# A change to a kernel

A Trainium2 kernel in raw Bass. Each change is traced through the code before it is run; then its result is given, and at the end why.

## The inputs

From the reference program:

~~~python
kernel_name = 'mk_early_fusion_d2_tok_img256_r4_1a2104'
~~~

The reference program's inputs, by name, type and shape:

~~~text
x: float32 [128, 1, 224, 224]
txt: float32 [128, 32, 64]
L0_tok_W: float32 [7, 64]
L0_tok_b: float32 [64]
L0_attn_ln_w: float32 [64]
L0_attn_ln_b: float32 [64]
L0_attn_Wu: float32 [64, 128]
L0_attn_bu: float32 [128]
L0_attn_Wv: float32 [64, 128]
L0_attn_bv: float32 [128]
L0_attn_Wbase: float32 [64, 128]
L0_attn_bbase: float32 [128]
L0_attn_q_w: float32 [1, 128]
L0_attn_q_b: float32 [1, 128]
L0_attn_k_w: float32 [1, 128]
L0_attn_k_b: float32 [1, 128]
L0_attn_w_rel: float32 [2047]
L0_attn_Wo: float32 [128, 64]
L0_attn_bo: float32 [64]
L0_ffn_hl_w: float32 [4, 16, 64]
L0_ffn_hl_b: float32 [4, 16]
L0_ffn_wq: float32 [4, 4, 16, 16]
L0_ffn_wk: float32 [4, 16, 16]
L0_ffn_wv: float32 [4, 16, 16]
L0_ffn_gate_w: float32 [4, 4, 64]
L0_ffn_gate_b: float32 [4, 4]
L0_ffn_ln_g: float32 [16]
L0_ffn_ln_b: float32 [16]
L0_ffn_fc1_w: float32 [16, 16]
L0_ffn_fc1_b: float32 [16]
L0_ffn_fc2_w: float32 [16, 16]
L0_ffn_fc2_b: float32 [16]
L0_ffn_fnorm_g: float32 [16]
L0_ffn_fnorm_b: float32 [16]
L0_ffn_fgate_w: float32 [4, 64]
L1_attn_Wk: float32 [64, 64]
L1_attn_Wv: float32 [64, 64]
L1_attn_Wr: float32 [64, 64]
L1_attn_Wo: float32 [64, 64]
L1_attn_Wk_ffn: float32 [64, 256]
L1_attn_Wv_ffn: float32 [256, 64]
L1_attn_Wr_ffn: float32 [64, 64]
L1_attn_g1: float32 [64]
L1_attn_b1: float32 [64]
L1_attn_g2: float32 [64]
L1_attn_b2: float32 [64]
L1_attn_spatial_decay: float32 [64]
L1_attn_spatial_first: float32 [64]
L1_ffn_Wr: float32 [64, 64]
L1_ffn_br: float32 [64]
L1_ffn_W1: float32 [64, 64, 128]
L1_ffn_b1: float32 [64, 128]
L1_ffn_W2: float32 [64, 128, 64]
L1_ffn_b2: float32 [64, 64]
~~~

## The kernel

This version passes the check below. Parts that the changes do not touch are left out, as marked.

~~~python
from contextlib import ExitStack
import numpy as np
import concourse.bass as bass
from concourse import mybir
F32 = mybir.dt.float32
BF16 = mybir.dt.bfloat16
U32 = mybir.dt.uint32
ALU = mybir.AluOpType
ACT = mybir.ActivationFunctionType
AX_X = mybir.AxisListType.X
ds = bass.ds
B, IMG, TXT, D = 128, 224, 32, 64
GRID = 8
NTOK = GRID * GRID + TXT
P = 128
G = 4
NG = B // G
GC = G * D
FC = (G // 2) * NTOK
# ... lines 20 to 22 left out
NX = 64
SLOT = 128
NBLK = 2 * B * NTOK // SLOT + NX
# ... lines 26 to 35 stand in the diff
    eng.wait_ge(sem, value)
def grouped(eng, n, *stages, unroll=2):
    lmax = max(lag for lag, _ in stages)
    lo = -(-(lmax + 2) // unroll) * unroll
    def step(t, first, last):
        for lag, stage in stages:
            if isinstance(t, int) and not first <= t - lag < last:
                continue
            stage(t - lag, (t - lag) % unroll)
    for t in range(lo):
        step(t, 0, n)
    with eng.Fori(lo // unroll, n // unroll) as turn:
        for u in range(unroll):
            for lag, stage in stages:
                stage(turn * unroll + (u - lag), (u - lag) % unroll)
    for t in range(n, n + lmax):
        step(t, 0, n)
class Link:
    def __init__(self, eng, sem, g, per, at=0):
        self.eng, self.sem, self.base, self.per, self.n = eng, sem, g * per + at, per - at, 0
    def __call__(self, ins):
        self.n += 1
        assert self.n <= self.per
        ins.then_inc(self.sem, 1)
        self.eng.wait_ge(self.sem, self.base + self.n)
def build(nc, t_in, out):
    ctx = ExitStack()
    with ctx:
        def sb(name, shape, dt=F32):
            return ctx.enter_context(nc.sbuf_tensor(name, shape, dt))
        def sem(name):
            return ctx.enter_context(nc.semaphore(name))
        class Arena:
            def __init__(self, tile):
                self.tile, self.at = tile, 0
            def __call__(self, name, shape):
                n = int(np.prod(shape[1:]))
                t = self.tile[0:shape[0], self.at:self.at + n]
                self.at += n
                assert self.at <= self.tile.shape[1], name
                dims = " ".join(f"d{i}" for i in range(len(shape) - 1))
                sizes = {f"d{i}": v for i, v in enumerate(shape[1:])}
                return t if len(shape) == 2 else t.rearrange(f"p ({dims}) -> p {dims}", **sizes)
        PS = ctx.enter_context(nc.psum_tensor("PS", [P, 8, 512], F32))
# ... lines 80 to 82 left out
        H = sb("H", [NTOK, B * D])
        XR = sb("XR", [P, B * D])
        ident = sb("ident", [P, P])
        loads, late_loads, zeroed = [], [], []
        def weight(name, shape, *parts):
            w = sb(name, shape)
            for where, src in parts:
                loads.append((w[where], src))
            return w
# ... lines 92 to 94 left out
        every = slice(None)
# ... lines 96 to 162 left out
        def spread(v, reps, n):
            return bass.AP(v.tensor, v.offset, [[0, reps], [1, n]])
# ... lines 165 to 177 left out
        c_g1, c_b1, c_g2, c_b2, c_w, c_u = (both("c_" + n, t_in["L1_attn_" + n]) for n in
                                            ("g1", "b1", "g2", "b2", "spatial_decay", "spatial_first"))
        c_start = tabs("c_start", [P, FC])
        c_decay = tabs("c_decay", [P, FC])
        d_wr = diagonal("d_wr", t_in["L1_ffn_Wr"])
# ... lines 183 to 192 stand in the diff
        t0, ta, tb, tc, td = (Arena(arena) for _ in range(5))
        ximg = t0("ximg", [RB, 2, G, 2, IMG])
        Y1 = XR[0:RB, :].rearrange("p (c r n) -> p c r n", c=2, r=4)
# ... lines 196 to 199 left out
        ones = sb("ones", [1, P])
        mhalf = sb("mhalf", [P, 16])
        stat = sb("stat", [P, 2, 3, 8])
        rstd = sb("rstd", [P, 2, 8])
        xc = sb("xc", [P, 2, GC])
        sq = sb("sq", [P, 2, GC])
        xn = sb("xn", [P, 2, GC])
        xF = sb("xF", [P, 2, FC])
# ... lines 208 to 272 left out
        w1 = tc("w1", [P, FC])
        w2 = tc("w2", [P, FC])
        w3 = tc("w3", [P, FC])
        w4 = tc("w4", [P, FC])
        sy = tc("sy", [P, FC])
# ... lines 278 to 308 stand in the diff
        img_in = [sem("img_in0"), sem("img_in1")]
        const_set, mask_set = sem("const_set"), sem("mask_set")
        rows_done, rows_kept = sem("rows_done"), sem("rows_kept")
        cols_done, cols_kept = sem("cols_done"), sem("cols_kept")
        wrep_done, gsel_done = sem("wrep_done"), sem("gsel_done")
        tok_done, tok_kept = sem("tok_done"), sem("tok_kept")
        tokT_done, tokT_kept = sem("tokT_done"), sem("tokT_kept")
        hank_done, rope_chain, rope_set = sem("hank_done"), sem("rope_chain"), sem("rope_set")
        ln_chain = sem("ln_chain")
        ln_var, ln_rstd, ln_xn = sem("ln_var"), sem("ln_rstd"), sem("ln_xn")
        ln_xT, ln_xF = sem("ln_xT"), sem("ln_xF")
        a_proj, a_silu = sem("a_proj"), sem("a_silu")
        a_rope, a_kpart, a_ropec = sem("a_rope"), sem("a_kpart"), sem("a_ropec")
        a_qk_done, a_kern, a_kernc = sem("a_qk_done"), sem("a_kern"), sem("a_kernc")
        a_av, a_uo, a_wo_done, a_h = sem("a_av"), sem("a_uo"), sem("a_wo_done"), sem("a_h")
        (b_sx, b_sxF, b_vs, b_vx, b_pad, b_k, b_kk, b_q, b_qk, b_s, b_max, b_sub, b_exp, b_pt, b_ptk, b_av, b_avk, b_bt, b_den, b_o, b_om, b_oT, b_oF, b_gate, b_gd, b_ge, b_gs, b_m1, b_pw1, b_r1, b_hn, b_fxT, b_fxF, b_fc1, b_h1, b_fc2, b_y, b_yT, b_pw2, b_r2, b_fo, b_foT, b_foF, b_fg, b_wd, b_we, b_h, b_chain4, b_chain5) = map(sem, (
            "b_sx b_sxF b_vs b_vx b_pad b_k b_kk b_q b_qk b_s b_max b_sub b_exp b_pt b_ptk b_av b_avk b_bt b_den b_o b_om b_oT b_oF b_gate b_gd b_ge b_gs b_m1 b_pw1 b_r1 b_hn b_fxT b_fxF b_fc1 b_h1 b_fc2 b_y b_yT b_pw2 b_r2 b_fo b_foT b_foF b_fg b_wd b_we b_h b_chain4 b_chain5").split())
        (c_kv, c_kvS, c_chain, c_arg, c_exp, c_sy, c_wod, c_x1, c_x2, c_var2, c_rstd2, c_xn2, c_xT2, c_h2F, c_ff, c_krS, c_kkS, c_r2S, c_vfd, c_fc, c_h, tab_set) = map(sem, (
# ... lines 327 to 334 stand in the diff
        block = ctx.enter_context(nc.Block())
        x_img = t_in["x"].rearrange("(g i) o (c p) w -> g p (i o c) w", i=G, c=2)
        def bank(i, parts, cols):
            return PS[0:parts, i, 0:cols]
        def hgroup(g):
            return H[:, ds(g * GC, GC)]
        def ln_sums(eng, g, u, k):
            c = ln_chain
            c0 = k * NG * 5 + g * 5
            v = hgroup(g).rearrange("p (b d) -> p b d", d=D)
            s = stat[0:NTOK, u, 0, 0:G]
            m = stat[0:NTOK, u, 1, 0:G]
            xcg, sqg = xc[0:NTOK, u, :], sq[0:NTOK, u, :]
            eng.tensor_reduce(s, v, AX_X, ALU.add).then_inc(c, 1)
            eng.wait_ge(c, c0 + 1)
            eng.tensor_scalar(m, s, -1.0 / D, None, ALU.mult).then_inc(c, 1)
            eng.wait_ge(c, c0 + 2)
            eng.tensor_tensor(xcg.rearrange("p (b d) -> p b d", d=D), v,
                              m.unsqueeze(2).broadcast_to([NTOK, G, D]), ALU.add).then_inc(c, 1)
            eng.wait_ge(c, c0 + 3)
            eng.tensor_tensor(sqg, xcg, xcg, ALU.mult).then_inc(c, 1)
            eng.wait_ge(c, c0 + 4)
            eng.tensor_reduce(s, sqg.rearrange("p (b d) -> p b d", d=D), AX_X, ALU.add).then_inc(c, 1)
            eng.wait_ge(c, c0 + 5)
        @block.sync
# ... lines 360 to 366 stand in the diff
                         t_in["txt"].rearrange("b t d -> t b d")).then_inc(txt_in, 16)
            def load_images(g, u):
                wait(sp, rows_done, g - 1)
# ... lines 370 to 393 stand in the diff
                             H[:, c * CH * D:(c + 1) * CH * D].rearrange("p (b d) -> p b d", d=D)).then_inc(out_sem, 16)
            sp.wait_ge(out_sem, 16 * (B // CH))
        @block.tensor
        def _(pe):
# ... lines 398 to 448 left out
            def a_project(g, u):
# ... lines 450 to 459 left out
                for q in range(2):
                    mm = pe.matmul(PS[0:NTOK, V_, q * 256:(q + 1) * 256], xF[:, u, q * NTOK:(q + 1) * NTOK],
                                   a_wv[:, :, :].rearrange("p k e -> p (k e)"), start=False, stop=True,
                                   skip_group_check=True)
# ... lines 464 to 494 left out
            def to_features(src, dst_bank, rows=NTOK):
                for q in range(2):
                    mm = pe.transpose(PS[:, dst_bank, q * NTOK:(q + 1) * NTOK], src[:, q * P:(q + 1) * P],
                                      ident[0:NTOK, 0:NTOK])
                return mm
# ... lines 500 to 655 left out
            def c_transpose2(g, u):
                pe.wait_ge(c_xn2, g + 1)
                wait(pe, c_h2F, g)
                to_features(xn2[:, u, :], T2).then_inc(c_xT2, 1)
# ... lines 660 to 680 left out
            grouped(pe, NG, (1, c_transpose), (3, c_transpose2), (1, c_kvr), (3, c_mix), (2, c_out), (3, c_values))
            pe.wait_ge(c_h, NG)
# ... lines 683 to 721 stand in the diff
                wait(pe, e_h, g - 1)
                for k in range(EB):
                    mm = pe.matmul(PS[:, 2 + u % 2, k * SLOT:(k + 1) * SLOT], wx[0:D + 1, u, k, 0:NHX],
                                   xT[:, u % 2, k * SLOT:(k + 1) * SLOT], start=True, stop=True)
                mm.then_inc(e_up, 1)
            def e_output(g, u):
# ... lines 728 to 736 stand in the diff
        def _(act):
            act.wait_ge(weights_in, 16 * len(loads))
# ... lines 739 to 754 left out
            for k in range(B // 8):
                act.wait_ge(tokT_done, k + 1)
                act.activation(H[0:64, k * 512:(k + 1) * 512], bank(k % 2, 64, 512), ACT.Identity).then_inc(tokT_kept, 1)
            T_, B_, S_, U_, V_ = range(5)
            def a_features(g, u):
                act.wait_ge(ln_xT, g + 1)
                wait(act, a_proj, (g - 1) * 4)
                act.activation(xF[:, u, :], bank(T_, P, FC), ACT.Identity, bias=a_lnb[:, :],
                               scale=a_lnw[:, :]).then_inc(ln_xF, 1)
            def a_silus(g, u):
                wait(act, a_rope, g - 1)
                wait(act, a_uo, g - 1)
                for k, (bk, dst, bias) in enumerate(((B_, Bs, a_bb), (S_, Bw, a_bs), (U_, U, a_bu))):
                    act.wait_ge(a_proj, g * 4 + k + 1)
                    act.activation(dst[:, u, :], bank(bk, P, G * NTOK), ACT.Silu, bias=bias[:, :]).then_inc(a_silu, 1)
# ... lines 770 to 774 left out
            def copy_out(dst, src, **kw):
                return act.activation(dst, src, ACT.Identity, **kw)
# ... lines 777 to 849 left out
            act.wait_ge(tab_set, 3)
            T_, A_, R_, OO, T2, K0, K1, ZZ = range(8)
            def c_features(g, u):
                act.wait_ge(ln_xT, 2 * NG + g + 1)
                wait(act, c_kv, g - 1)
                act.activation(xF[:, u, :], bank(T_, P, FC), ACT.Identity, bias=c_b1[:, :], scale=c_g1[:, :]).then_inc(ln_xF, 1)
# ... lines 856 to 870 left out
            def c_relu2(g, u):
# ... lines 872 to 875 left out
                act.activation(r2S[:, :], PS[0:NTOK, ZZ, 0:GC], ACT.Tanh, scale=0.5).then_inc(c_r2S, 1)
                act.wait_ge(c_krS, g + 1)
                act.activation(kk2[:, :, :], kr[:, :, :], ACT.Square).then_inc(c_kkS, 1)
            grouped(act, NG, (1, c_features), (3, c_features2), (1, c_kvs), (3, c_relu2), (2, c_exps))
            act.wait_ge(c_h, NG)
# ... lines 881 to 908 stand in the diff
            pool.memset(mhalf[:, :], -0.5).then_inc(const_set, 1)
            pool.memset(Vx[:, :, :, :].rearrange("p a b c -> p (a b c)"), 0.0).then_inc(const_set, 1)
# ... lines 911 to 919 left out
            def a_power(g, u):
                pool.wait_ge(ln_var, g + 1)
                wait(pool, ln_xn, g - 1)
                pool.tensor_tensor(rstd[0:NTOK, u, 0:G], stat[0:NTOK, u, 2, 0:G], mhalf[0:NTOK, 0:G],
                                   ALU.pow).then_inc(ln_rstd, 1)
            def a_kparts(g, u):
                pool.wait_ge(a_silu, g * 4 + 2)
                wait(pool, a_rope, g - 1)
                for dst, src, tab in ((ka, Bs, rk[0]), (kb, Bw, rk[1])):
                    pool.tensor_tensor(dst[:, u, :].rearrange("p (b t) -> p b t", b=G),
                                       src[:, u, :].rearrange("p (b t) -> p b t", b=G),
                                       tab[:, :].unsqueeze(1).broadcast_to([P, G, NTOK]), ALU.mult).then_inc(a_kpart, 1)
            grouped(pool, NG, (0, a_power), (1, a_kparts))
            pool.wait_ge(a_h, NG)
            def b_power(g, u):
                pool.wait_ge(ln_var, NG + g + 1)
                wait(pool, ln_xn, NG + g - 1)
                pool.tensor_tensor(rstd[0:NTOK, u, 0:G], stat[0:NTOK, u, 2, 0:G], mhalf[0:NTOK, 0:G],
                                   ALU.pow).then_inc(ln_rstd, 1)
# ... lines 939 to 947 left out
            def b_weigh(g, u):
                pool.wait_ge(b_gs, g + 1)
                wait(pool, b_pw1, g)
                pool.tensor_tensor(M1[:, :].rearrange("p (m d) -> p m d", d=DH),
                                   OT[:, u, :, :].rearrange("p b (m d) -> p (b m) d", d=DH),
                                   gs[:, :].unsqueeze(2).broadcast_to([NTOK, G * NM, DH]), ALU.mult).then_inc(b_m1, 1)
            def b_pow1(g, u):
                pool.wait_ge(b_pw1, g + 1)
                pool.tensor_tensor(hst[:, 3, :], hst[:, 2, :], mhalf[0:NTOK, :], ALU.pow).then_inc(b_r1, 1)
            def b_pow2(g, u):
                pool.wait_ge(b_pw2, g + 1)
                pool.tensor_tensor(hst[:, 3, :], hst[:, 2, :], mhalf[0:NTOK, :], ALU.pow).then_inc(b_r2, 1)
# ... lines 960 to 962 left out
            def c_power(g, u):
                pool.wait_ge(ln_var, 2 * NG + g + 1)
                wait(pool, ln_xn, 2 * NG + g - 1)
                pool.tensor_tensor(rstd[0:NTOK, u, :], stat[0:NTOK, u, 2, :], mhalf[0:NTOK, 0:2 * G],
                                   ALU.pow).then_inc(ln_rstd, 1)
            def c_power2(g, u):
                pool.wait_ge(c_var2, g + 1)
                wait(pool, c_xn2, g - 1)
                pool.tensor_tensor(hst2[:, u, G:2 * G], hst2[:, u, 0:G], mhalf[0:NTOK, 0:G], ALU.pow).then_inc(c_rstd2, 1)
            grouped(pool, NG, (0, c_power), (2, c_power2))
            pool.wait_ge(c_h, NG)
# ... lines 974 to 999 stand in the diff
            n = 0
            for (w, b_), (ws, bs_), (t0, t1, t2) in (((a_qk[0], a_qk[1]), (a_qks[0], a_qks[1]), rq),
# ... lines 1002 to 1019 left out
            dve.wait_ge(tokT_kept, B // 8)
            dve.wait_ge(txt_in, 16)
            K_, O_, W_ = 5, 6, 7
            def a_ln(g, u):
                wait(dve, ln_rstd, g - 1)
                ln_sums(dve, g, u, 0)
                dve.tensor_scalar(stat[0:NTOK, u, 2, 0:G], stat[0:NTOK, u, 0, 0:G], (1 + EPS5) / D,
                                  EPS5 * EPS5, ALU.mult, ALU.add).then_inc(ln_var, 1)
            def a_norm(g, u):
                dve.wait_ge(ln_rstd, g + 1)
                wait(dve, ln_xT, g - 1)
# ... lines 1031 to 1221 left out
            def rows_of(t):
                return t.rearrange("p (b d) -> p b d", d=D)
            def c_ln(g, u):
                wait(dve, ln_rstd, 2 * NG + g - 1)
                ln_sums(dve, g, u, 2)
                s_ = stat[0:NTOK, u, 0, 0:G]
# ... lines 1228 to 1249 left out
            def c_wkv2(g, u):
# ... lines 1251 to 1264 left out
                dve.tensor_tensor(sy[:, :], w3[:, :], w2[:, :], ALU.mult).then_inc(c_sy, 1)
            def c_resid(g, u):
# ... lines 1267 to 1272 left out
                s_, m_ = hst2[:, u, 0:G], hst2[:, u, G:2 * G]
# ... lines 1274 to 1280 left out
                dve.tensor_scalar(s_, s_, 1.0 / D, EPS5, ALU.mult, ALU.add).then_inc(c_var2, 1)
            def c_norm2(g, u):
                dve.wait_ge(c_rstd2, g + 1)
                wait(dve, c_xT2, g - 1)
                dve.tensor_tensor(rows_of(xn2[:, u, :]), rows_of(hc2[:, u, :]),
                                  hst2[:, u, G:2 * G].unsqueeze(2).broadcast_to([NTOK, G, D]), ALU.mult).then_inc(c_xn2, 1)
            def c_end(g, u):
                dve.wait_ge(c_vfd, g + 1)
                link = Link(dve, c_fc, g, 3)
                link(dve.scalar_tensor_tensor(fT2[:, :], r2S[:, :], 1.0, PS[0:NTOK, ZZ, GC:2 * GC], ALU.add, ALU.mult))
                link(dve.scalar_tensor_tensor(fT2[:, :], fT2[:, :], 0.5, X2[:, u, :], ALU.mult, ALU.add))
                link(dve.tensor_tensor(hgroup(g), hgroup(g), fT2[:, :], ALU.add))
# ... lines 1293 to 1374 stand in the diff
                link(dve.tensor_tensor(rows_of(Y2g[:, t]), rows_of(Y2g[:, t]), gate[1], ALU.mult))
                link(dve.tensor_tensor(XR[0:NTOK, t], XR[0:NTOK, t], Y2g[:, t], ALU.add))
                dve.tensor_tensor(H[:, t], H[:, t], XR[0:NTOK, t], ALU.add).then_inc(d_comb, 1)
# ... lines 1378 to 1382 left out
def _constants():
# ... lines 1384 to 1396 left out
        sel[m, r, c] = 1
    half = E_ATT // 2
    inv = (10000.0 ** (-np.arange(half, dtype=np.float32) / np.float32(half))).astype(np.float32)
# ... lines 1400 to 1405 stand in the diff
    }
def kernel(**inputs):
# ... lines 1408 to 1410 left out
    arrays, t_in = {}, {}
# ... lines 1412 to 1414 left out
              "t_fc2_w": ("L0_ffn_fc2_w", (1, 0), (DH, DH)), "t_gate_w": ("L0_ffn_gate_w", (0, 2, 1), (NH, NE * DH, NE))}
    for name, (source, axes, shape) in turned.items():
        inputs[name] = np.ascontiguousarray(np.transpose(inputs[source], axes)).reshape(shape)
# ... lines 1418 to 1425 stand in the diff
        arrays[f"in_{name}_dram"] = a
        t_in[name] = nc.dram_tensor(f"in_{name}_dram", a.shape, mybir.dt.from_np(a.dtype), kind="ExternalInput").ap()
    out = nc.dram_tensor("out_0_dram", (B, NTOK, D), F32, kind="ExternalOutput").ap()
# ... lines 1429 to 1431 left out
~~~

## The check

Each version is built for the chip and then run in the instruction-level simulator with its race detector on. The run must end, and the outputs must be finite and agree with the reference within bounds. A version can fail by a data race, a semaphore race, a deadlock, NaN or inf, wrong values, a read of memory that it has not written, or a refusal by the build. The simulator fills memory that was never written with NaN and refuses most reads of bytes that still belong to an earlier tile. The race detector takes semaphore waits and drains, with what follows from them, as order. Queue order serves between TensorE's matmuls and transposes, except in the row-tile case below; on another engine it does not order a compute instruction's write after an earlier compute instruction's read, whatever the distance. It also counts as data races, when nothing orders them, two engines on one PSUM bank and 32-partition quadrant, reads included; two matmuls from different row tiles of one tiling mode into one bank and quadrant; and two Pool instructions in which different Q7 cores both read or both write the same 16 partitions, the cores being counted from each operand's start partition. A wait on an engine's compute instruction covers its earlier compute instructions. Most reads of SBUF or PSUM bytes last written under another tensor's name are refused, padding included.

## Change 1, to the kernel above

~~~diff
--- before.py
+++ after.py
@@ -26,10 +26,15 @@
 NHX = 128
 EB = 4
 CH = B // 4
+GD = 8
+NR = B // GD
+GDC = GD * D
+ROW = D + 1
+TRASH = 2 * B * NTOK
 NU = G * NH
 E_ATT = 128
 EPS5, EPS8 = 1e-5, 1e-8
-C_LINKS, D_LINKS = 14, 12
+C_LINKS = 14
 def wait(eng, sem, value):
     if isinstance(value, int) and value <= 0:
         return
@@ -183,10 +188,12 @@
         d_br = weight("d_br", [1, G, NX],
                       *[((every, b, every), t_in["L1_ffn_br"].rearrange("(o e) -> o e", o=1)) for b in range(G)])
         d_tri = weight("d_tri", [NTOK, NTOK], ((every, every), t_in["c_tri"][0:NTOK, 0:NTOK]))
-        d_trix = weight("d_trix", [NX, NX], ((every, every), t_in["c_tri"][0:NX, 0:NX]))
-        d_iota = weight("d_iota", [NTOK, NBLK], ((every, every), spread(t_in["c_iota"], NTOK, NBLK)))
+        d_iota = weight("d_iota", [P, NX], ((every, every), spread(t_in["c_iota"], P, NX)))
+        d_step = weight("d_step", [P, 9], ((every, every), t_in["c_step"]))
+        d_tokf = weight("d_tokf", [NTOK, B * 2], ((every, every), t_in["c_tok"]))
+        d_tok = sb("d_tok", [NTOK, NR, GD, 2], U32)
         d_trib = sb("d_trib", [NTOK, NTOK], BF16)
-        d_oneb = sb("d_oneb", [NTOK, 1], BF16)
+        d_oneb = sb("d_oneb", [NTOK, P], BF16)
         onesq = sb("onesq", [P, P])
         cmask = tabs("cmask", [NTOK, NE, NTOK // 2]).bitcast(BF16)
         identb = tabs("identb", [NTOK, NTOK // 2]).bitcast(BF16)
@@ -278,31 +285,43 @@
         fT = tc("fT", [NTOK, GC])
         def bf(name, n):
             return td(name, [NTOK, n // 2]).bitcast(BF16)
-        OH1, OH2, OHs = (bf(n, B * NX) for n in ("OH1", "OH2", "OHs"))
-        OD = td("OD", [NTOK, B * NX])
-        Lg = sb("Lg", [NTOK, 2, G, NX])
-        m8 = sb("m8", [NTOK, 2, G, 8])
-        i8 = sb("i8", [NTOK, 2, G, 8], U32)
+        OH = [bf(f"OH{u}", 2 * GD * NX) for u in range(2)]
+        OHs = [bf(f"OHs{u}", GD * NX) for u in range(2)]
+        dxc = td("dxc", [NTOK, 2, GDC])
+        dsq = td("dsq", [NTOK, GDC])
+        dxn = td("dxn", [NTOK, 2, GDC])
+        dxF = td("dxF", [P, 2, 2 * FC])
+        dst = td("dst", [NTOK, 2, 4, GD])
+        Lg = td("Lg", [NTOK, 2, GD, NX])
+        m8 = td("m8", [NTOK, 2, GD, 8])
+        i8 = td("i8", [NTOK, 2, GD, 8]).bitcast(U32)
+        TI = td("TI", [NTOK, 2, 2, GD])
+        slx = td("slx", [NTOK, GDC])
+        slg = td("slg", [NTOK, GDC])
+        slp = td("slp", [NTOK, 2, GDC])
+        TS_ = td("TS_", [NTOK, 2 * GD])
+        cc, cap, off = (td(n, [P, 2, NX]) for n in ("cc", "cap", "off"))
+        fill, offn, dif, capx, ccx = (td(n, [P, NX]) for n in ("fill", "offn", "dif", "capx", "ccx"))
+        over = td("over", [P, NX, 7])
+        nb = td("nb", [P, 2, NX + 1])
+        tab1, tab2, tabx = (td(n, [P, 2, NX]) for n in ("tab1", "tab2", "tabx"))
+        bex = td("bex", [P, 2])
+        SLu = sb("SLu", [NTOK, 2, 2, GD], U32)
         TV = sb("TV", [NTOK, 2, B])
-        TI = sb("TI", [NTOK, 2, B])
-        TS_ = sb("TS_", [NTOK, 2, B])
-        SLu = sb("SLu", [NTOK, 2, B], U32)
-        cnt = sb("cnt", [NX, 3, B])
-        cs = sb("cs", [NX, 8])
-        cmp = sb("cmp", [NX, NBLK])
-        blk = sb("blk", [1, NBLK])
         blku = sb("blku", [1, NBLK], U32)
+        XG = Arena(XR)("XG", [NTOK, 2, GD, 2, ROW])
         te = Arena(arena)
-        xb = te("xb", [P, 4, EB, D])
-        wx = te("wx", [P, 4, EB, NHX + D])
+        xb = te("xb", [P, 4, EB, ROW])
+        wx = te("wx", [P, 4, EB, NHX + 2 * D])
         xT = te("xT", [D + 1, 2, EB * SLOT])
         hT = te("hT", [P, 2, EB * SLOT])
         yb = te("yb", [P, 2, EB, D])
         Y2g = te("Y2g", [NTOK, B * D])
-        zt = sb("zt", [P, 1024])
+        zt = sb("zt", [P, 16, ROW])
+        ztf = sb("ztf", [P, 16])
         wpack = t_in["t_experts"]
-        XD = nc.dram_tensor("routed_rows", (NBLK * SLOT, D), F32, kind="Internal").ap()
-        YD = nc.dram_tensor("expert_rows", (NBLK * SLOT, D), F32, kind="Internal").ap()
+        XD = nc.dram_tensor("routed_rows", (NBLK * SLOT, ROW), F32, kind="Internal").ap()
+        YD = nc.dram_tensor("expert_rows", (TRASH + P, D), F32, kind="Internal").ap()
         weights_in = sem("weights_in")
         late_in, zeros_set = sem("late_in"), sem("zeros_set")
         txt_in = sem("txt_in")
@@ -327,8 +346,9 @@
             "c_kv c_kvS c_chain c_arg c_exp c_sy c_wod c_x1 c_x2 c_var2 c_rstd2 c_xn2 c_xT2 c_h2F c_ff c_krS c_kkS c_r2S c_vfd c_fc c_h tab_set").split())
         c_tab = sem("c_tab")
         out_sem = sem("out_sem")
-        (d_xr, d_lg, d_lgS, d_m8, d_i8, d_top, d_chain, d_diff, d_exp, d_oh, d_cnt, d_nblk, d_base, d_off, d_rank, d_rankS, d_slots, d_cmp, d_blkp, d_blk, zeros_out, scat, e_ones, e_xT, e_xTs, e_up, e_h, e_down, e_y, e_go, d_go, d_sum, d_comb) = map(sem, (
-            "d_xr d_lg d_lgS d_m8 d_i8 d_top d_chain d_diff d_exp d_oh d_cnt d_nblk d_base d_off d_rank d_rankS d_slots d_cmp d_blkp d_blk zeros_out scat e_ones e_xT e_xTs e_up e_h e_down e_y e_go d_go d_sum d_comb").split())
+        (d_lg, d_lgS, d_m8, d_i8, d_top, d_ohs, d_rank, d_book, d_cell, d_slots, d_rows, d_tokc, d_exp, d_diff, d_fin, d_blkp, d_blk, zt_set, zeros_out, e_ones, e_xT, e_xTs, e_up, e_h, e_down, e_y, go, d_comb) = map(sem, (
+            "d_lg d_lgS d_m8 d_i8 d_top d_ohs d_rank d_book d_cell d_slots d_rows d_tokc d_exp d_diff d_fin d_blkp d_blk zt_set zeros_out e_ones e_xT e_xTs e_up e_h e_down e_y go d_comb").split())
+        scat = [sem(f"scat{u}") for u in range(2)]
         e_in = [sem(f"e_in{u}") for u in range(4)]
         e_st = [sem(f"e_st{u}") for u in range(2)]
         gath = [sem(f"gath{c}") for c in range(4)]
@@ -360,7 +380,7 @@
         def _(sp):
             for dst, src in loads:
                 sp.dma_start(dst, src).then_inc(weights_in, 16)
-            sp.wait_ge(zeros_set, len(zeroed) + 1)
+            sp.wait_ge(zeros_set, len(zeroed))
             for dst, src in late_loads:
                 sp.dma_start(dst, src).then_inc(late_in, 16)
             sp.dma_start(H[GRID * GRID:NTOK, :].rearrange("p (b d) -> p b d", d=D),
@@ -370,24 +390,28 @@
                 sp.dma_start(ximg[:, u, :, :, :].rearrange("p i c w -> p (i c) w"),
                              x_img[ds(g, 1)].rearrange("o p n w -> p (o n) w")).then_inc(img_in[u], 16)
             grouped(sp, NG, (0, load_images))
-            sp.wait_ge(zeros_set, len(zeroed) + 1)
-            xd = XD.rearrange("(n p r) d -> n p (r d)", p=P, r=1024 // D)
+            sp.wait_ge(zt_set, 3)
+            xd = XD.rearrange("(n p r) d -> n p (r d)", p=P, r=16)
             for n in range(xd.shape[0]):
-                sp.dma_start(xd[n], zt[:, :]).then_inc(zeros_out, 16)
+                sp.dma_start(xd[n], zt[:, :, :].rearrange("p r d -> p (r d)")).then_inc(zeros_out, 16)
             def load_blocks(g, u):
-                wait(sp, e_down, g - 3)
+                wait(sp, e_st[u % 2], (g - 2 - u % 2) * 32)
                 sp.dma_start(xb[:, u, :, :], XD[ds(g * (EB * SLOT), EB * SLOT)].rearrange("(k p) d -> p k d", p=P)
                              ).then_inc(e_in[u], 16)
                 for k in range(EB):
                     e = sp.value_load(blku[0:1, ds(g * EB + k, 1)], min_val=0, max_val=NX - 1)
                     sp.dma_start(wx[:, u, k, :], wpack[ds(e, 1)].rearrange("o p w -> p (o w)")).then_inc(e_in[u], 16)
-            def store_blocks(g, u):
-                sp.wait_ge(e_y, g + 1)
-                sp.dma_start(YD[ds(g * (EB * SLOT), EB * SLOT)].rearrange("(k p) d -> p k d", p=P),
-                             yb[:, u % 2, :, :]).then_inc(e_st[u % 2], 16)
-            sp.wait_ge(scat, 16 * 2 * B)
+            for u in range(2):
+                sp.wait_ge(scat[u], 16 * B)
             sp.wait_ge(d_blk, 1)
-            grouped(sp, NBLK // EB, (0, load_blocks), (3, store_blocks), unroll=4)
+            grouped(sp, NBLK // EB, (0, load_blocks), unroll=4)
+            for st in e_st:
+                sp.wait_ge(st, 16 * NBLK // 2)
+            yd = YD[0:TRASH, :].rearrange("(k t b) d -> k t (b d)", k=2, t=NTOK)
+            for c in range(B // CH):
+                for k, dst in enumerate((XR, Y2g)):
+                    sp.dma_start(dst[0:NTOK, c * CH * D:(c + 1) * CH * D],
+                                 yd[k, :, c * CH * D:(c + 1) * CH * D]).then_inc(gath[c], 16)
             for c in range(B // CH):
                 sp.wait_ge(d_comb, c + 1)
                 sp.dma_start(out[c * CH:(c + 1) * CH].rearrange("b t d -> t b d"),
@@ -683,39 +707,43 @@
             def d_transpose(g, u):
                 pe.wait_ge(ln_xn, 3 * NG + g + 1)
                 wait(pe, ln_xF, 3 * NG + g)
-                to_features(xn[0:NTOK, u, :], 0).then_inc(ln_xT, 1)
+                for q in range(4):
+                    mm = pe.transpose(PS[:, 0, q * NTOK:(q + 1) * NTOK], dxn[:, u, q * P:(q + 1) * P], ident[0:NTOK, 0:NTOK])
+                mm.then_inc(ln_xT, 1)
             def d_logits(g, u):
                 pe.wait_ge(ln_xF, 3 * NG + g + 1)
                 wait(pe, d_lgS, g)
-                pe.matmul(bank(1, NTOK, G * NX), ones[:, 0:NTOK], d_br[:, :, :].rearrange("p b e -> p (b e)"),
+                pe.matmul(bank(1, NTOK, GD * NX), ones[:, 0:NTOK],
+                          d_br[:, :, :].rearrange("p b e -> p (b e)").unsqueeze(1).broadcast_to([1, GD // G, G * NX]),
                           start=True, stop=True)
-                for q in range(2):
-                    mm = pe.matmul(PS[0:NTOK, 1, q * 2 * NX:(q + 1) * 2 * NX], xF[:, u, q * NTOK:(q + 1) * NTOK],
+                for q in range(4):
+                    mm = pe.matmul(PS[0:NTOK, 1, q * 2 * NX:(q + 1) * 2 * NX], dxF[:, u, q * NTOK:(q + 1) * NTOK],
                                    flat(d_wr), start=False, stop=True, skip_group_check=True)
                 mm.then_inc(d_lg, 1)
-            grouped(pe, NG, (1, d_transpose), (1, d_logits))
-            pe.wait_ge(d_oh, 3)
-            for b in range(B):
-                mm = pe.matmul(PS[0:NX, 2, b:b + 1], OHs[:, b * NX:(b + 1) * NX], d_oneb[:, :], start=True, stop=True)
-            mm.then_inc(d_cnt, 1)
-            pe.wait_ge(d_nblk, 1)
-            pe.matmul(PS[0:NX, 3, 0:1], d_trix[:, :], cs[:, 0:1], start=True, stop=True).then_inc(d_base, 1)
-            pe.wait_ge(d_cmp, 1)
-            pe.matmul(PS[0:1, 3, 0:NBLK], onesq[0:NX, 0:1], cmp[:, :], start=True, stop=True).then_inc(d_blkp, 1)
-            pe.wait_ge(d_off, 1)
             def d_ranks(g, u):
-                wait(pe, d_rankS, g - 1)
-                pe.matmul(bank(4 + u, NTOK, 512), onesq[0:NX, 0:NTOK], OD[0:NX, ds(g * 512, 512)], start=True, stop=False)
-                pe.matmul(bank(4 + u, NTOK, 512), d_trib[:, :], OHs[:, ds(g * 512, 512)], start=False,
-                          stop=True).then_inc(d_rank, 1)
-            grouped(pe, B // 8, (0, d_ranks))
+                pe.wait_ge(d_ohs, g + 1)
+                wait(pe, d_slots, g - 1)
+                pe.matmul(bank(2 + u, NTOK, GD * NX), d_trib[:, :], OHs[u][:, :], start=True, stop=True)
+                for b in range(1, GD):
+                    pe.matmul(PS[0:NTOK, 2 + u, b * NX:GD * NX], d_oneb[:, 0:NTOK], OHs[u][:, 0:(GD - b) * NX],
+                              start=False, stop=True, skip_group_check=True)
+                for b in range(GD):
+                    mm = pe.matmul(bank(4 + u, P, NX), d_oneb[:, :], OHs[u][:, b * NX:(b + 1) * NX],
+                                   start=(b == 0), stop=(b == GD - 1))
+                mm.then_inc(d_rank, 1)
+            pe.wait_ge(tab_set, 5)
+            grouped(pe, NR, (1, d_transpose), (1, d_logits), (1, d_ranks))
+            pe.wait_ge(d_fin, 1)
+            for h in range(2):
+                mm = pe.matmul(PS[0:1, 6, h * P:(h + 1) * P], bex[:, h:h + 1], ident[:, :], start=True, stop=True)
+            mm.then_inc(d_blkp, 1)
             pe.wait_ge(e_ones, 2)
             def e_transpose(g, u):
                 pe.wait_ge(e_in[u], (g - u) * (4 * (1 + EB)) + 16 * (1 + EB))
                 wait(pe, e_xTs, g - 1)
-                pe.sem_inc(e_go, 1)
+                pe.sem_inc(go, 1)
                 for k in range(EB):
-                    mm = pe.transpose(PS[0:D, u % 2, k * SLOT:(k + 1) * SLOT], xb[:, u, k, :], ident[:, :])
+                    mm = pe.transpose(PS[0:D, u % 2, k * SLOT:(k + 1) * SLOT], xb[:, u, k, 0:D], ident[:, :])
                 mm.then_inc(e_xT, 1)
             def e_hidden(g, u):
                 pe.wait_ge(e_xTs, g + 1)
@@ -728,9 +756,8 @@
                 pe.wait_ge(e_h, g + 1)
                 wait(pe, e_y, g - 1)
                 for k in range(EB):
-                    o = PS[:, 4 + u % 2, k * D:(k + 1) * D]
-                    pe.matmul(o, hT[:, u % 2, k * SLOT:(k + 1) * SLOT], wx[:, u, k, NHX:NHX + D], start=True, stop=False)
-                    mm = pe.matmul(o, onesq[96:97, :], wx[96:97, u, k, 0:D], start=False, stop=True)
+                    mm = pe.matmul(PS[:, 4 + u % 2, k * D:(k + 1) * D], hT[:, u % 2, k * SLOT:(k + 1) * SLOT],
+                                   wx[:, u, k, NHX:NHX + D], start=True, stop=True)
                 mm.then_inc(e_down, 1)
             grouped(pe, NBLK // EB, (0, e_transpose), (2, e_output), (1, e_hidden), unroll=4)
         @block.scalar
@@ -881,28 +908,32 @@
             def d_features(g, u):
                 act.wait_ge(ln_xT, 3 * NG + g + 1)
                 wait(act, d_lg, g - 1)
-                copy_out(xF[:, u, :], bank(0, P, FC)).then_inc(ln_xF, 1)
+                copy_out(dxF[:, u, :], bank(0, P, 2 * FC)).then_inc(ln_xF, 1)
+            def d_keep(g, u):
+                act.wait_ge(ln_xn, 3 * NG + g + 1)
+                wait(act, scat[u], (g - u) * (8 * 2 * GD))
+                copy_out(XG[:, u, :, :, 0:D], dxn[:, u, :].rearrange("p (b d) -> p b d", d=D).unsqueeze(2)
+                         .broadcast_to([NTOK, GD, 2, D])).then_inc(d_rows, 1)
             def d_logitsS(g, u):
                 act.wait_ge(d_lg, g + 1)
-                wait(act, d_i8, (g - 1) * G)
-                copy_out(Lg[:, u, :, :], bank(1, NTOK, G * NX).rearrange("p (b e) -> p b e", b=G)).then_inc(d_lgS, 1)
-            grouped(act, NG, (1, d_features), (1, d_logitsS))
+                wait(act, d_i8, (g - 1) * GD)
+                copy_out(Lg[:, u, :, :], bank(1, NTOK, GD * NX).rearrange("p (b e) -> p b e", b=GD)).then_inc(d_lgS, 1)
+            grouped(act, NR, (1, d_features), (1, d_logitsS), (1, d_keep))
             act.wait_ge(d_diff, 1)
             act.activation(TV[:, 1, :], TV[:, 1, :], ACT.Exp).then_inc(d_exp, 1)
             def e_rows(g, u):
                 act.wait_ge(e_xT, g + 1)
                 wait(act, e_up, g - 1)
                 copy_out(xT[0:D, u % 2, :], bank(u % 2, D, EB * SLOT)).then_inc(e_xTs, 1)
-            def e_out(g, u):
-                act.wait_ge(e_down, g + 1)
-                wait(act, e_st[u % 2], (g - u % 2) * 8)
-                copy_out(yb[:, u % 2, :, :], bank(4 + u % 2, P, EB * D).rearrange("p (k d) -> p k d", k=EB)).then_inc(e_y, 1)
-            grouped(act, NBLK // EB, (0, e_rows), (2, e_out), unroll=4)
+            grouped(act, NBLK // EB, (0, e_rows), unroll=4)
         @block.gpsimd
         def _(pool):
             for tile in zeroed:
                 pool.memset(tile[:], 0.0).then_inc(zeros_set, 1)
-            pool.memset(zt[:, :], 0.0).then_inc(zeros_set, 1)
+            pool.memset(zt[:, :, :].rearrange("p r d -> p (r d)"), 0.0).then_inc(zt_set, 1)
+            pool.memset(ztf[:, :], float(TRASH)).then_inc(zt_set, 1)
+            pool.wait_ge(zt_set, 2)
+            pool.tensor_copy(zt.bitcast(U32)[:, :, D], ztf[:, :]).then_inc(zt_set, 1)
             pool.memset(onesq[:, :], 1.0).then_inc(const_set, 1)
             pool.memset(d_oneb[:, :], 1.0).then_inc(const_set, 1)
             pool.memset(ones[:, :], 1.0).then_inc(const_set, 1)
@@ -974,26 +1005,29 @@
             def d_power(g, u):
                 pool.wait_ge(ln_var, 3 * NG + g + 1)
                 wait(pool, ln_xn, 3 * NG + g - 1)
-                pool.tensor_tensor(rstd[0:NTOK, u, 0:G], stat[0:NTOK, u, 2, 0:G], mhalf[0:NTOK, 0:G],
-                                   ALU.pow).then_inc(ln_rstd, 1)
-            def d_keep(g, u):
-                pool.wait_ge(ln_xn, 3 * NG + g + 1)
-                pool.tensor_copy(XR[0:NTOK, ds(g * GC, GC)], xn[0:NTOK, u, :]).then_inc(d_xr, 1)
-            grouped(pool, NG, (0, d_power), (1, d_keep))
-            pool.wait_ge(zeros_out, 16 * (NBLK * SLOT * D // (P * 1024)))
-            pool.wait_ge(d_slots, 1)
-            pool.wait_ge(d_xr, NG)
-            for b in range(B):
-                for k in range(2):
-                    pool.indirect_dma_start(XD, bass.IndirectOffsetOnAxis(SLu[:, k, b:b + 1], 0),
-                                            XR[0:NTOK, b * D:(b + 1) * D], None).then_inc(scat, 16)
-            pool.wait_ge(scat, 16 * 2 * B)
-            for st in e_st:
-                pool.wait_ge(st, 16 * (NBLK // EB // 2))
-            for b in range(B):
-                for k, dst in enumerate((XR, Y2g)):
-                    pool.indirect_dma_start(dst[0:NTOK, b * D:(b + 1) * D], None, YD,
-                                            bass.IndirectOffsetOnAxis(SLu[:, k, b:b + 1], 0)).then_inc(gath[b // CH], 16)
+                pool.tensor_tensor(dst[:, u, 3, :], dst[:, u, 2, :], mhalf[0:NTOK, 0:GD], ALU.pow).then_inc(ln_rstd, 1)
+            def d_label(g, u):
+                wait(pool, scat[u], (g - u) * (8 * 2 * GD))
+                pool.tensor_copy(XG.bitcast(U32)[:, u, :, :, D], d_tok[:, ds(g, 1), :, :].rearrange("p o b k -> p (o b) k")).then_inc(d_tokc, 1)
+            def d_scatter(g, u):
+                pool.wait_ge(d_slots, g + 1)
+                pool.wait_ge(d_rows, g + 1)
+                pool.wait_ge(d_tokc, g + 1)
+                pool.sem_inc(go, 1)
+                for b in range(GD):
+                    for k in range(2):
+                        pool.indirect_dma_start(XD, bass.IndirectOffsetOnAxis(SLu[:, u, k, b:b + 1], 0),
+                                                XG[:, u, b, k, :], None).then_inc(scat[u], 16)
+            pool.wait_ge(zeros_out, 16 * (NBLK // 16))
+            pool.wait_ge(tab_set, 4)
+            grouped(pool, NR, (0, d_power), (1, d_label), (2, d_scatter))
+            def e_back(g, u):
+                pool.wait_ge(e_y, g + 1)
+                pool.sem_inc(go, 1)
+                for k in range(EB):
+                    pool.indirect_dma_start(YD, bass.IndirectOffsetOnAxis(xb.bitcast(U32)[:, u, k, D:D + 1], 0),
+                                            yb[:, u % 2, k, :], None).then_inc(e_st[u % 2], 16)
+            grouped(pool, NBLK // EB, (2, e_back), unroll=4)
         @block.vector
         def _(dve):
             dve.wait_ge(weights_in, 16 * len(loads))
@@ -1293,82 +1327,116 @@
                 dve.sem_inc(c_h, 1)
             grouped(dve, NG, (2, c_wkv1), (0, c_ln), (2, c_wkv2), (3, c_end), (2, c_resid), (0, c_norm), (2, c_norm2))
             dve.wait_ge(c_h, NG)
-            def d_ln(g, u):
+            link = Link(dve, tab_set, 0, 5, 3)
+            link(dve.tensor_copy(d_tok[:, :, :, :].rearrange("p r b k -> p (r b k)"), d_tokf[:, :]))
+            link(dve.tensor_copy(d_trib[:, :], d_tri[:, :]))
+            link = Link(dve, c_tab, 0, 10, 5)
+            for t in (cc, cap, off, tabx):
+                link(dve.memset(t[:, :, :].rearrange("p a e -> p (a e)"), 0.0))
+            link(dve.memset(nb[:, :, :].rearrange("p a e -> p (a e)"), 0.0))
+            def sums_of(t):
+                return t.rearrange("p (b d) -> p b d", d=D)
+            def d_sums(g, u):
                 wait(dve, ln_rstd, 3 * NG + g - 1)
-                ln_sums(dve, g, u, 3)
-                dve.tensor_scalar(stat[0:NTOK, u, 2, 0:G], stat[0:NTOK, u, 0, 0:G], 1.0 / D, EPS5,
-                                  ALU.mult, ALU.add).then_inc(ln_var, 1)
+                link = Link(dve, ln_chain, g, 5)
+                link.base += 3 * NG * 5
+                v, s_, m_ = sums_of(H[:, ds(g * GDC, GDC)]), dst[:, u, 0, :], dst[:, u, 1, :]
+                link(dve.tensor_reduce(s_, v, AX_X, ALU.add))
+                link(dve.tensor_scalar(m_, s_, -1.0 / D, None, ALU.mult))
+                link(dve.tensor_tensor(sums_of(dxc[:, u, :]), v, m_.unsqueeze(2).broadcast_to([NTOK, GD, D]), ALU.add))
+                link(dve.tensor_tensor(dsq[:, :], dxc[:, u, :], dxc[:, u, :], ALU.mult))
+                link(dve.tensor_reduce(s_, sums_of(dsq[:, :]), AX_X, ALU.add))
+                dve.tensor_scalar(dst[:, u, 2, :], s_, 1.0 / D, EPS5, ALU.mult, ALU.add).then_inc(ln_var, 1)
             def d_norm(g, u):
                 dve.wait_ge(ln_rstd, 3 * NG + g + 1)
                 wait(dve, ln_xT, 3 * NG + g - 1)
-                wait(dve, d_xr, g - 1)
-                dve.tensor_tensor(rows_of(xn[0:NTOK, u, :]), rows_of(xc[0:NTOK, u, :]),
-                                  rstd[0:NTOK, u, 0:G].unsqueeze(2).broadcast_to([NTOK, G, D]), ALU.mult).then_inc(ln_xn, 1)
+                wait(dve, d_rows, g - 1)
+                dve.tensor_tensor(sums_of(dxn[:, u, :]), sums_of(dxc[:, u, :]),
+                                  dst[:, u, 3, :].unsqueeze(2).broadcast_to([NTOK, GD, D]), ALU.mult).then_inc(ln_xn, 1)
             def d_best(g, u):
                 dve.wait_ge(d_lgS, g + 1)
-                dve.sem_inc(d_go, 1)
-                for b in range(G):
+                dve.sem_inc(go, 1)
+                for b in range(GD):
                     dve.max(out=m8[:, u, b, :], in_=Lg[:, u, b, :]).then_inc(d_m8, 1)
-                dve.wait_ge(d_m8, g * G + G)
-                dve.sem_inc(d_go, 1)
-                for b in range(G):
+                dve.wait_ge(d_m8, g * GD + GD)
+                dve.sem_inc(go, 1)
+                for b in range(GD):
                     dve.max_index(out=i8[:, u, b, :], in_max=m8[:, u, b, :], in_values=Lg[:, u, b, :]).then_inc(d_i8, 1)
-                dve.tensor_copy(TV[:, :, ds(g * G, G)], m8[:, u, :, 0:2].rearrange("p b k -> p k b")).then_inc(d_top, 1)
-                dve.wait_ge(d_i8, g * G + G)
-                dve.tensor_copy(TI[:, :, ds(g * G, G)], i8[:, u, :, 0:2].rearrange("p b k -> p k b")).then_inc(d_top, 1)
-            grouped(dve, NG, (2, d_best), (0, d_ln), (0, d_norm))
-            dve.wait_ge(d_top, 2 * NG)
-            dve.tensor_copy(d_trib[:, :], d_tri[:, :]).then_inc(d_oh, 1)
+                dve.tensor_copy(TV[:, :, ds(g * GD, GD)], m8[:, u, :, 0:2].rearrange("p b k -> p k b"))
+                dve.wait_ge(d_i8, g * GD + GD)
+                dve.tensor_copy(TI[:, u, :, :], i8[:, u, :, 0:2].rearrange("p b k -> p k b")).then_inc(d_top, 1)
+                dve.wait_ge(d_top, g * 2 + 1)
+                wait(dve, d_rank, g - 1)
+                dve.tensor_tensor(OH[u][:, :].rearrange("p (m e) -> p m e", e=NX),
+                                  TI[:, u, :, :].rearrange("p k b -> p (k b)").unsqueeze(2).broadcast_to([NTOK, 2 * GD, NX]),
+                                  d_iota[0:NTOK, :].unsqueeze(1).broadcast_to([NTOK, 2 * GD, NX]), ALU.is_equal).then_inc(d_top, 1)
+                dve.wait_ge(d_top, g * 2 + 2)
+                dve.tensor_tensor(OHs[u][:, :], OH[u][:, 0:GD * NX], OH[u][:, GD * NX:2 * GD * NX], ALU.add).then_inc(d_ohs, 1)
+            def d_places(g, u):
+                n = 1 - u
+                dve.wait_ge(d_rank, g + 1)
+                dve.tensor_tensor(capx[:, :], cap[:, u, :], off[:, u, :], ALU.add)
+                dve.tensor_tensor(ccx[:, :], cc[:, u, :], off[:, u, :], ALU.add)
+                link = Link(dve, d_book, g, 13, 0)
+                link(dve.tensor_tensor(cc[:, n, :], cc[:, u, :], bank(4 + u, P, NX), ALU.add))
+                link(dve.tensor_tensor(fill[:, :], cc[:, n, :], cap[:, u, :], ALU.subtract))
+                link(dve.tensor_tensor(over[:, :, :], fill[:, :].unsqueeze(2).broadcast_to([P, NX, 7]),
+                                       d_step[:, 2:9].unsqueeze(1).broadcast_to([P, NX, 7]), ALU.is_gt))
+                link(dve.tensor_copy(nb[:, 0, 0:1], nb[:, 1, NX:NX + 1]))
+                link(dve.tensor_reduce(nb[:, 0, 1:NX + 1], over[:, :, :], AX_X, ALU.add))
+                link(dve.tensor_tensor_scan(nb[:, 1, :], onesq[:, 0:NX + 1], nb[:, 0, :], 0.0, ALU.mult, ALU.add))
+                dve.scalar_tensor_tensor(cap[:, n, :], nb[:, 0, 1:NX + 1], float(SLOT), cap[:, u, :], ALU.mult, ALU.add)
+                link(dve.scalar_tensor_tensor(offn[:, :], nb[:, 1, 0:NX], float(SLOT), cap[:, u, :], ALU.mult, ALU.subtract))
+                link(dve.tensor_tensor(dif[:, :], offn[:, :], off[:, u, :], ALU.subtract))
+                x, y = slx[:, :].rearrange("p (b e) -> p b e", e=NX), slg[:, :].rearrange("p (b e) -> p b e", e=NX)
+                def each(t):
+                    return t[0:NTOK, :].unsqueeze(1).broadcast_to([NTOK, GD, NX])
+                link(dve.tensor_tensor(x, bank(2 + u, NTOK, GD * NX).rearrange("p (b e) -> p b e", e=NX), each(ccx), ALU.add))
+                link(dve.tensor_tensor(y, x, each(capx), ALU.is_ge))
+                link(dve.tensor_tensor(y, y, each(dif), ALU.mult))
+                link(dve.tensor_tensor(x, x, y, ALU.add))
+                dve.tensor_tensor(slp[:, :, :], slx[:, :].unsqueeze(1).broadcast_to([NTOK, 2, GDC]),
+                                  OH[u][:, :].rearrange("p (k m) -> p k m", k=2), ALU.mult).then_inc(d_cell, 1)
+                dve.scalar_tensor_tensor(fill[:, :], nb[:, 0, 1:NX + 1], 0.0, dif[:, :], ALU.is_gt, ALU.mult)
+                j = d_step[:, 0:2].unsqueeze(2).broadcast_to([P, 2, NX])
+                dve.tensor_tensor(tab1[:, :, :], nb[:, 1, 0:NX].unsqueeze(1).broadcast_to([P, 2, NX]), j, ALU.is_le)
+                dve.tensor_tensor(tab2[:, :, :], nb[:, 1, 1:NX + 1].unsqueeze(1).broadcast_to([P, 2, NX]), j, ALU.is_le).then_inc(d_cell, 1)
+                dve.wait_ge(d_cell, g * 4 + 2)
+                dve.tensor_reduce(TS_[:, :], slp[:, :, :].rearrange("p k (b e) -> p (k b) e", e=NX), AX_X, ALU.add)
+                dve.tensor_tensor(off[:, n, :], off[:, u, :], fill[:, :], ALU.add)
+                dve.tensor_tensor(tab1[:, :, :], tab1[:, :, :], tab2[:, :, :], ALU.subtract).then_inc(d_cell, 1)
+                dve.wait_ge(d_cell, g * 4 + 3)
+                wait(dve, scat[u], (g - u) * (8 * 2 * GD))
+                dve.tensor_copy(SLu[:, u, :, :].rearrange("p k b -> p (k b)"), TS_[:, :]).then_inc(d_slots, 1)
+                dve.tensor_tensor(tabx[:, :, :], tabx[:, :, :], tab1[:, :, :], ALU.add).then_inc(d_cell, 1)
+                dve.wait_ge(d_cell, g * 4 + 4)
+            grouped(dve, NR, (1, d_norm), (2, d_places), (0, d_sums), (1, d_best))
             dve.tensor_tensor(TV[:, 1, :], TV[:, 1, :], TV[:, 0, :], ALU.subtract).then_inc(d_diff, 1)
-            def seq(t):
-                return t.rearrange("p (b e) -> p b e", e=NX)
-            iota = d_iota[:, 0:NX].unsqueeze(1).broadcast_to([NTOK, B, NX])
-            link = Link(dve, d_chain, 0, D_LINKS)
-            for k, oh in enumerate((OH1, OH2)):
-                link(dve.tensor_tensor(seq(oh[:, :]), TI[:, k, :].unsqueeze(2).broadcast_to([NTOK, B, NX]), iota, ALU.is_equal))
-            dve.tensor_tensor(OHs[:, :], OH1[:, :], OH2[:, :], ALU.add).then_inc(d_oh, 2)
+            link = Link(dve, d_top, 0, 2 * NR + 4, 2 * NR)
+            link(dve.tensor_tensor(tab1[:, :, :], tabx[:, :, :], d_iota[:, :].unsqueeze(1).broadcast_to([P, 2, NX]), ALU.mult))
+            dve.tensor_reduce(bex[:, :], tab1[:, :, :], AX_X, ALU.add).then_inc(d_fin, 1)
             dve.wait_ge(d_exp, 1)
             link(dve.tensor_scalar(TV[:, 0, :], TV[:, 1, :], 1.0, None, ALU.add))
             link(dve.reciprocal(TV[:, 0, :], TV[:, 0, :]))
             link(dve.tensor_tensor(TV[:, 1, :], TV[:, 1, :], TV[:, 0, :], ALU.mult))
-            dve.wait_ge(d_cnt, 1)
-            link(dve.tensor_tensor_scan(cnt[:, 0, :], onesq[0:NX, 0:B], PS[0:NX, 2, 0:B], 0.0, ALU.mult, ALU.add))
-            link(dve.tensor_tensor(cnt[:, 1, :], cnt[:, 0, :], PS[0:NX, 2, 0:B], ALU.subtract))
-            link(dve.tensor_scalar(cmp[:, :], d_iota[0:NX, :], float(SLOT), cnt[:, 0, B - 1:B], ALU.mult, ALU.is_lt))
-            dve.tensor_reduce(cs[:, 0:1], cmp[:, :], AX_X, ALU.add).then_inc(d_nblk, 1)
-            dve.wait_ge(d_base, 1)
-            link(dve.tensor_scalar(cs[:, 2:3], PS[0:NX, 3, 0:1], float(SLOT), None, ALU.mult))
-            link(dve.tensor_tensor(cs[:, 3:4], PS[0:NX, 3, 0:1], cs[:, 0:1], ALU.add))
-            dve.tensor_scalar(cmp[:, :], d_iota[0:NX, :], cs[:, 3:4], None, ALU.is_ge).then_inc(d_cmp, 1)
-            link(dve.tensor_scalar(cnt[:, 2, :], cnt[:, 1, :], cs[:, 2:3], None, ALU.add))
-            dve.tensor_tensor(seq(OD[0:NX, :]), cnt[:, 2, :].unsqueeze(2).broadcast_to([NX, B, NX]),
-                              ident[0:NX, 0:NX].unsqueeze(1).broadcast_to([NX, B, NX]), ALU.mult).then_inc(d_off, 1)
             dve.wait_ge(d_blkp, 1)
-            link(dve.tensor_scalar(blk[:, :], PS[0:1, 3, 0:NBLK], float(NX - 1), None, ALU.min))
-            dve.tensor_copy(blku[:, :], blk[:, :]).then_inc(d_blk, 1)
-            def d_slot(g, u):
-                dve.wait_ge(d_rank, g + 1)
-                link = Link(dve, d_chain, g, 4)
-                link.base = D_LINKS + g * 4
-                for k, oh in enumerate((OH1, OH2)):
-                    pr = (xc, sq)[k][0:NTOK, :, :].rearrange("p a b -> p (a b)")
-                    ins = dve.tensor_tensor(pr, bank(4 + u, NTOK, 512), oh[:, ds(g * 512, 512)], ALU.mult)
-                    link(ins)
-                    ins = dve.tensor_reduce(TS_[:, k, ds(g * 8, 8)], seq(pr), AX_X, ALU.add)
-                    link(ins)
-                dve.sem_inc(d_rankS, 1)
-            grouped(dve, B // 8, (0, d_slot))
-            dve.tensor_copy(SLu[:, :, :], TS_[:, :, :]).then_inc(d_slots, 1)
+            dve.tensor_copy(blku[:, :], PS[0:1, 6, 0:NBLK]).then_inc(d_blk, 1)
+            dve.wait_ge(d_rows, NR)
             dve.memset(xT[D:D + 1, 0, :], 1.0).then_inc(e_ones, 1)
             dve.memset(xT[D:D + 1, 1, :], 1.0).then_inc(e_ones, 1)
             def e_relu(g, u):
                 dve.wait_ge(e_up, g + 1)
                 wait(dve, e_down, g - 1)
                 dve.tensor_scalar(hT[:, u % 2, :], bank(2 + u % 2, P, EB * SLOT), 0.0, None, ALU.max).then_inc(e_h, 1)
-            grouped(dve, NBLK // EB, (1, e_relu), unroll=4)
-            link = Link(dve, d_sum, 0, 2 * (B // CH))
+            def e_out(g, u):
+                dve.wait_ge(e_down, g + 1)
+                wait(dve, e_st[u % 2], (g - u % 2) * 32)
+                dve.tensor_tensor(yb[:, u % 2, :, :], PS[:, 4 + u % 2, 0:EB * D].rearrange("p (k d) -> p k d", k=EB),
+                                  wx[:, u, :, NHX + D:NHX + 2 * D], ALU.add).then_inc(e_y, 1)
+            grouped(dve, NBLK // EB, (1, e_relu), (2, e_out), unroll=4)
+            link = Link(dve, c_tab, 0, 10 + 2 * (B // CH), 10)
             for c in range(B // CH):
-                dve.wait_ge(gath[c], 16 * 2 * CH)
+                dve.wait_ge(gath[c], 16 * 2)
                 t = slice(c * CH * D, (c + 1) * CH * D)
                 gate = [TV[:, k, c * CH:(c + 1) * CH].unsqueeze(2).broadcast_to([NTOK, CH, D]) for k in range(2)]
                 dve.tensor_tensor(rows_of(XR[0:NTOK, t]), rows_of(XR[0:NTOK, t]), gate[0], ALU.mult)
@@ -1400,6 +1468,8 @@
     ang = np.arange(NTOK, dtype=np.float32)[None, :] * inv[:, None]
     return {
         "c_tri": np.triu(np.ones((P, P)), 1), "c_iota": np.arange(NBLK),
+        "c_step": np.concatenate([np.arange(NBLK).reshape(2, P).T, np.tile(SLOT * np.arange(7), (P, 1))], axis=1),
+        "c_tok": (np.arange(NTOK)[:, None, None] * B + np.arange(B)[None, :, None] + B * NTOK * np.arange(2)).reshape(NTOK, 2 * B),
         "c_ident": np.eye(P), "c_antid": np.eye(NTOK)[::-1], "c_filt": filt.T, "c_sel": sel.reshape(7, P),
         "c_jmask": (np.arange(P)[:, None] % GRID == np.arange(GRID)[None, :]),
         "c_cos": np.concatenate([np.cos(ang)] * 2), "c_sin": np.concatenate([-np.sin(ang), np.sin(ang)]),
@@ -1418,8 +1488,8 @@
     for source in {v[0] for v in turned.values()}:
         del inputs[source]
     w1, b1, w2, b2 = (inputs.pop("L1_ffn_" + n) for n in ("W1", "b1", "W2", "b2"))
-    pack = np.zeros((NX, P, NHX + D), np.float32)
-    pack[:, 0:D, 0:NHX], pack[:, D, 0:NHX], pack[:, 96, 0:D], pack[:, :, NHX:] = w1, b1, b2, w2
+    pack = np.zeros((NX, P, NHX + 2 * D), np.float32)
+    pack[:, 0:D, 0:NHX], pack[:, D, 0:NHX], pack[:, :, NHX:NHX + D], pack[:, :, NHX + D:] = w1, b1, w2, b2[:, None, :]
     inputs["t_experts"] = pack
     for name, a in list(inputs.items()) + [(k, np.ascontiguousarray(v, dtype=np.float32)) for k, v in _constants().items()]:
         a = np.ascontiguousarray(a)
~~~

### Trace

1. Hunks, in order.
 - Constants: GD=8, NR=16, GDC=512, ROW=65, TRASH=24576; D_LINKS is gone.
 - Weights: d_trix goes, d_iota becomes [128,64], d_step, d_tokf and d_tok are new, d_oneb widens to 128 columns.
 - Buffers: router tiles move to arena td, XG is laid over XR, xb rows become 65 wide, wx becomes 256 wide, zt is reshaped and ztf is new, and XD/YD are reshaped.
 - Semaphores: d_book, d_cell, d_ohs, d_rows, d_tokc, d_fin, zt_set, go and scat[2] are new.
 - SP: labelled zero rows, block loads, and plain final loads from YD.
 - PE: eight batches per trip, ranks inside the loop (banks 2+u and 4+u), and block experts into bank 6.
 - ACT: d_features, d_keep, d_logitsS, with e_out removed.
 - Pool: zt label, d_label, d_scatter, e_back.
 - DVE: d_sums, d_norm, d_best, d_places, final table, e_out.
 - Host: c_step, c_tok, and the pack with b2 spread over rows.

2. Space in td. OH 2×512, OHs 2×256, dxc 1024, dsq 512, dxn 1024, dxF 768, dst 64, Lg 1024, m8 128, i8 128, TI 32, slx 512, slg 512, slp 1024, TS_ 16, cc/cap/off 384, five small tiles 320, over 448, nb 130, tables 384, bex 2: together 9972 words. te takes 1040+4096+1024+1024+512+8192 = 15888 words. The arena's own size is left out, but te is the larger. Nothing there points to a refusal.

3. Zero rows. `pool.wait_ge(zt_set, 2)` precedes the label copy, which makes the third increment. SP waits `zt_set, 3`. XD has 32768 rows, in pieces of 128×16, so 16 DMAs, and Pool waits 16·(256//16)=256. The counts agree.

4. One-time links. `Link(dve, tab_set, 0, 5, 3)` has base 3 and room 2, with two calls. PE waits 5, and Pool waits 4 for d_tok, the first of the two. `Link(dve, c_tab, 0, 10, 5)` has base 5, with four memsets plus nb making five. It needs c_tab to stand at 5, whose lines are left out.

5. Trip g=0 up to d_places. d_sums makes five link calls with base 480+5g, then ln_var. Pool d_power(0) answers with ln_rstd. d_norm(0) increments ln_xn. PE transposes four 96-column pieces into bank 0 (384 columns), ACT copies to dxF, and PE logits fill 512 columns of bank 1. ACT copies Lg. d_best makes 8 d_m8, 8 d_i8 and 2 d_top, then d_ohs. PE d_ranks(0) writes banks 2 and 4 and increments d_rank. Does the DVE order (1 d_norm), (2 d_places), (0 d_sums), (1 d_best) starve anyone? d_places(0) runs at step 2, after d_best(0) at step 1, and PE needs only d_ohs 1. No cycle here.

6. Hazards inside d_places(0). capx and ccx carry no increment of their own, but they are read only after later links, and a wait on a later instruction covers earlier ones. cap[:, n] is written while only cap[:, u] is read. slp, OH and TS_ are covered by the d_cell waits: slp gives 1, tab2 gives 2, the subtraction gives 3, tabx gives 4, matching g*4+2, +3 and +4. Initial cc, cap, off and nb were zeroed, so nothing unwritten is read. Ordering holds on this trip.

7. Does the count of d_book match its stride? The line is `link = Link(dve, d_book, g, 13, 0)`, so the base is 13g with room for 13. The calls are:
 - (1) cc[:, n]
 - (2) fill
 - (3) over
 - (4) nb[:, 0, 0:1]
 - (5) reduce into nb[:, 0, 1:]
 - (6) tensor_tensor_scan
 - (cap[:, n] is a bare `dve.scalar_tensor_tensor`, no link)
 - (7) offn
 - (8) dif
 - (9) x plus ccx
 - (10) y is_ge
 - (11) y times dif
 - (12) x plus y

 The slp product then increments d_cell, not d_book. Twelve increments come per trip against a stride of 13. The assertion `self.n <= self.per` allows 12, so the builder is silent.

8. Following it with numbers. At g=0 the base is 0, the waits are 1 to 12, each met, and d_book ends at 12. At g=1 the base is 13. The first call raises d_book to 13 and then waits for base+1 = 14. The engine that would make the next increment is DVE itself, stopped at that wait. Can another engine supply one? d_book is a new semaphore in this change and appears in no other printed line; unchanged left-out code cannot name it. The wait is never met.

9. Is there a rescue in the helper? `self.base = g * per + at` with at=0, and no `link.base` adjustment follows, unlike d_sums. g=1 runs in the peeled part of grouped: lmax=2, unroll 2, lo=4, so steps 0 to 3 are unrolled and d_places(1) is at step 3. DVE sticks there; PE then waits for d_slots or new d_ohs, ACT for d_lg, Pool for d_slots 2, SP for scat. All stop.

10. Remaining places, briefly. scat[u] receives 256 per trip of that parity, and (g-u)·128 matches; its final value is 16·128=2048, as SP waits. e_st[u%2] receives 64 per trip, and 32·(g-u%2) matches. d_top's final link has base 32 and four calls; the last c_tab link has base 10 and eight calls. The gath waits of 32 match two DMAs. SP loads over arena bytes only after both scat waits and d_blk, which follow the last router reads. Banks 2+u and 4+u are rewritten only after `wait(pe, d_slots, g - 1)`, past the DVE reads.

11. Weighing. No race or refusal is visible before step 3 of the router loop, and DMA, PSUM and ordering counts elsewhere agree. The d_book stride of 13 against 12 calls blocks DVE on every schedule at the first link of g=1. The forecast is a hang.

Verdict before the run: it deadlocks (chance of passing: 3 in 100).

### Result

The version deadlocked.

~~~text
DeadlockException: Deadlock detected!
simulate(): machine quiescent with 17 timeline(s) still parked — deadlock:
  core 0 I-11657: parked on SemWait { wait: SyncWait { sync_type: semaphore, id: 219, ant_name: Some("d_book"), wait_mode: sem_ge_imm, wait_value: Some(14), wait_reg: None }, receive_overhead_ns: 7 }
  core 0 I-259: parked on SemWait { wait: SyncWait { sync_type: semaphore, id: 240, ant_name: Some("scat0"), wait_mode: sem_ge_imm, wait_value: Some(2048), wait_reg: None }, receive_overhead_ns: 0 }
  core 0 I-5050: parked on SemWait { wait: SyncWait { sync_type: semaphore, id: 217, ant_name: Some("d_ohs"), wait_mode: sem_ge_imm, wait_value: Some(3), wait_reg: None }, receive_overhead_ns: 12 }
[cut]
~~~

## Why change 1 failed

Another version passed the same check. Against the failing version:

~~~diff
--- before.py
+++ after.py
@@ -1026,7 +1026,8 @@
                 pool.sem_inc(go, 1)
                 for k in range(EB):
                     pool.indirect_dma_start(YD, bass.IndirectOffsetOnAxis(xb.bitcast(U32)[:, u, k, D:D + 1], 0),
-                                            yb[:, u % 2, k, :], None).then_inc(e_st[u % 2], 16)
+                                            yb[:, u % 2, k, :], None, bounds_check=TRASH - 1,
+                                            oob_is_err=False).then_inc(e_st[u % 2], 16)
             grouped(pool, NBLK // EB, (2, e_back), unroll=4)
         @block.vector
         def _(dve):
@@ -1377,7 +1378,7 @@
                 dve.wait_ge(d_rank, g + 1)
                 dve.tensor_tensor(capx[:, :], cap[:, u, :], off[:, u, :], ALU.add)
                 dve.tensor_tensor(ccx[:, :], cc[:, u, :], off[:, u, :], ALU.add)
-                link = Link(dve, d_book, g, 13, 0)
+                link = Link(dve, d_book, g, 12)
                 link(dve.tensor_tensor(cc[:, n, :], cc[:, u, :], bank(4 + u, P, NX), ALU.add))
                 link(dve.tensor_tensor(fill[:, :], cc[:, n, :], cap[:, u, :], ALU.subtract))
                 link(dve.tensor_tensor(over[:, :, :], fill[:, :].unsqueeze(2).broadcast_to([P, NX, 7]),
~~~

`Link(dve, d_book, g, 13, 0)` sets the base to 13g, but each `d_places` makes twelve `link(...)` calls: cc, fill, over, the nb copy, the reduce, the scan, offn, dif, and the four operations on x and y. The bare `cap[:, n, :]` write increments nothing, and the slp product increments `d_cell`. At g=0 the waits run from 1 to 12 and the semaphore ends at 12. At g=1 the base is 13. The first call raises `d_book` to 13 and then waits for 14, which is the value parked in I-11657. The next increment would come from DVE itself, behind that wait. `assert self.n <= self.per` passes, since 12 is below 13.

DVE therefore never reaches `d_best(2)`, so an instruction stays parked on `d_ohs` 3. The scatters stop early, so another stays parked on `scat0` 2048.

The repair line `Link(dve, d_book, g, 12)` makes the base 12g, and this cures the fault. The `bounds_check` edit has no part in the hang. The deciding rule, that the base must equal the increments already made, comes from the code. A chip would hang too: the skill's hang page lists unsatisfiable semaphore waits as a cause.

The trace in hindsight. The forecast was right. Steps 7 and 8 decided it, and the printed wait on 14 confirms their count.
Step 9 is false in two details. "ACT for d_lg": PE issues `d_logits(2)` before it parks in `d_ranks(2)`, so ACT passes that wait and stops in `d_features(3)` on `ln_xT` 100. "Pool for d_slots 2": `d_power(3)` comes first and waits for `ln_var` 100, because `d_sums(3)` follows `d_places(1)`. Both come from the code; the cut message shows neither. Its PE alternatives resolve to `d_ohs` 3.
Step 4 rested on left-out `c_tab` lines and step 2 on the unseen arena size.
The result does not settle step 10's later phases. The trace also never examined the many `e_back` writes to row TRASH, which the passing version bounds away.

To carry over. When a helper computes wait values from a per-trip stride, count the increments in one trip and test the second trip, since an assertion of "at most" lets a stride that is too large through.
